# A change to a kernel

A Trainium2 kernel in Tile for eight cores. Each change is traced through the code before it is run; then its result is given, and at the end why.

## The inputs

From the reference program:

~~~python
kernel_name = 'mk_seq_preln_d1_jaxref_r8_80a1b8'
~~~

The reference program's inputs, by name, type and shape, before any split over the cores:

~~~text
L0_attn_x: bfloat16 [8, 512, 128]
L0_attn_Wq: bfloat16 [128, 128]
L0_attn_bq: bfloat16 [128]
L0_attn_Wk: bfloat16 [128, 128]
L0_attn_bk: bfloat16 [128]
L0_attn_Wv: bfloat16 [128, 128]
L0_attn_bv: bfloat16 [128]
L0_attn_Wo: bfloat16 [128, 128]
L0_attn_bo: bfloat16 [128]
L0_ffn_Wr: bfloat16 [8, 128]
L0_ffn_br: bfloat16 [8]
L0_ffn_W1: bfloat16 [8, 512, 128]
L0_ffn_b1: bfloat16 [8, 512]
L0_ffn_W2: bfloat16 [8, 128, 512]
L0_ffn_b2: bfloat16 [8, 128]
L0_ffn_gamma: bfloat16 [128]
L0_ffn_beta: bfloat16 [128]
~~~

## The kernel

This version passes the check below. Lines that stand in the diff are not repeated here, as marked.

~~~python
import contextlib
import numpy as np
import concourse.bass as bass
import concourse.tile as tile
from concourse import mybir
F32 = mybir.dt.float32
BF = mybir.dt.bfloat16
I32 = mybir.dt.int32
U32 = mybir.dt.uint32
ALU = mybir.AluOpType
AF = mybir.ActivationFunctionType
AX = mybir.AxisListType
ET = mybir.EngineType
PSUM = bass.MemoryType.PSUM
# ... lines 15 to 21 stand in the diff
        "L0_attn_x": (m, None, None),
        "L0_ffn_W1": (m, None, None),
# ... lines 24 to 29 stand in the diff
    I = {k[3:]: v for k, v in ins.items()}
    x = I["attn_x"]
    V, G, A, T = nc.vector, nc.gpsimd, nc.scalar, nc.tensor
    tab = np.zeros((128, 280), np.float32)
    tab[:, 0:128] = np.eye(128)
    for p in range(128):
        tab[p, 128 + 8 * (p // 8):128 + 8 * (p // 8) + 8] = 1.0
        tab[p, 256 + p // 8] = 1.0
        tab[p, 272:280] = np.arange(8)
# ... lines 39 to 58 stand in the diff
        cst = cp.tile([128, 280], F32, name="cst")
# ... lines 60 to 66 stand in the diff
        W1s = cp.tile([128, 4, 128], BF, name="W1s")
        nc.sync.dma_start(out=W1s[:], in_=I["ffn_W1"][0].rearrange("(fi p) d -> p fi d", p=128))
        W2s = cp.tile([128, 512], BF, name="W2s")
        nc.sync.dma_start(out=W2s[:], in_=I["ffn_W2"][0])
        b1r = cp.tile([4, 128], BF, name="b1r")
        nc.sync.dma_start(out=b1r[:], in_=I["ffn_b1"][0].rearrange("(fi p) -> fi p", p=128))
        def bcast(name, ap, n):
            t = cp.tile([128, n], BF, name=name)
            nc.sync.dma_start(out=t[:], in_=ap.partition_broadcast(128))
            return t
        bvB = bcast("bvB", I["attn_bv"][:], 128)
        boB = bcast("boB", I["attn_bo"][:], 128)
        wr = cp.tile([8, 128], BF, name="wr")
        nc.sync.dma_start(out=wr[:], in_=I["ffn_Wr"][:, :])
        br = cp.tile([8, 1], BF, name="br")
        nc.sync.dma_start(out=br[:], in_=I["ffn_br"][:].rearrange("(p o) -> p o", o=1))
        b2p = cp.tile([128, 128], BF, name="b2p")
        G.memset(b2p[:], 0.0)
        nc.sync.dma_start(out=b2p[0:8, :], in_=I["ffn_b2"][:, :])
        gammaB = bcast("gammaB", I["ffn_gamma"][:], 128)
        betaB = bcast("betaB", I["ffn_beta"][:], 128)
# ... lines 88 to 95 stand in the diff
        G.memset(onesb[:], 1.0)
        Va = cp.tile([128, 4, 16, 9], BF, name="Va")
        G.memset(Va[:], 1.0)
        mhalf = cp.tile([128, 1], F32, name="mhalf")
        G.memset(mhalf[:], -0.5)
# ... lines 101 to 107 stand in the diff
            t = cp.tile([128, 128], BF, name=f"rbp{i}")
            G.memset(t[:], 0.0)
# ... lines 110 to 249 stand in the diff
                        nm = wk.tile([128, 1], F32, name="snm")
# ... lines 251 to 446 stand in the diff
~~~

## The check

Each version is built for the chip and then run in the instruction-level simulator with its race detector on. The run must end, and the outputs must be finite and agree with the reference within bounds. A version can fail by a data race, a semaphore race, a deadlock, NaN or inf, wrong values, a read of memory that it has not written, or a refusal by the build. The simulator fills memory that was never written with NaN and refuses most reads of bytes that still belong to an earlier tile. Tile gives a tile its slot at its first write; tiles of one tag take their slots in the order in which the code first writes them, while other ready work may be reordered; a deadlock over slots is found when the kernel is built. The race detector takes semaphore waits and drains, with what follows from them, as order. Queue order serves between TensorE's matmuls and transposes, except in the row-tile case below; on another engine it does not order a compute instruction's write after an earlier compute instruction's read, whatever the distance. It also counts as data races, when nothing orders them, two engines on one PSUM bank and 32-partition quadrant, reads included; two matmuls from different row tiles of one tiling mode into one bank and quadrant; and two Pool instructions in which different Q7 cores both read or both write the same 16 partitions, the cores being counted from each operand's start partition. A wait on an engine's compute instruction covers its earlier compute instructions. Most reads of SBUF or PSUM bytes last written under another tensor's name are refused, padding included.

## Change 1, to the kernel above

~~~diff
--- before.py
+++ after.py
@@ -15,7 +15,6 @@
 SCALE = float(1.0 / np.sqrt(8.0))
 EPS = 1e-5
 SAFE = 60.0
-NDV = 6
 def input_shard_spec():
     m = ("core_a", "core_b", "hbm")
     return {
@@ -24,6 +23,57 @@
         "L0_ffn_W2": (m, None, None),
         "L0_ffn_b1": (m, None),
     }
+class Plan:
+    def __init__(self, bufs, t0):
+        self.bufs, self.t0, self.tasks = bufs, t0, []
+    def add(self, eng, dur, fn, deps=(), prio=0, alloc=None):
+        engs = (eng,) if isinstance(eng, str) else eng
+        durs = (dur,) if isinstance(dur, (int, float)) else dur
+        t = dict(engs=engs, durs=durs, fn=fn, deps=list(deps), prio=prio, alloc=alloc, users=[], fin=None, eng=None, n=len(self.tasks))
+        self.tasks.append(t)
+        return t
+    @staticmethod
+    def lat(a, b):
+        if a == b:
+            return 0 if a == "PE" else 130
+        return 200 if a == "PE" else 180 if b == "PE" else 140
+    def run(self):
+        free = {e: self.t0 for e in ("PE", "ACT", "DVE", "POOL", "NET")}
+        held = {c: [] for c in self.bufs}
+        todo = list(self.tasks)
+        while todo:
+            best = None
+            for t in todo:
+                if any(d["fin"] is None for d in t["deps"]):
+                    continue
+                wait = list(t["deps"])
+                if t["alloc"]:
+                    h = held[t["alloc"]]
+                    if len(h) >= self.bufs[t["alloc"]]:
+                        users = h[-self.bufs[t["alloc"]]]["users"]
+                        if any(u["fin"] is None for u in users):
+                            continue
+                        wait += users
+                opt = None
+                for e, d in zip(t["engs"], t["durs"]):
+                    es = free if e == "ALL" else () if e == "NET" else (e,)
+                    s = max([self.t0] + [free[x] for x in es] + [w["fin"] + self.lat(w["eng"], e) for w in wait])
+                    if opt is None or s + d < opt[1]:
+                        opt = (s, s + d, e)
+                key = (opt[0], t["prio"], t["n"])
+                if best is None or key < best[0]:
+                    best = (key, t, opt)
+            assert best is not None, [t["n"] for t in todo]
+            _, t, (s, f, e) = best
+            t["fin"], t["eng"], t["start"] = f, e, s
+            for x in (list(free) if e == "ALL" else (e,)):
+                free[x] = f
+            if t["alloc"]:
+                held[t["alloc"]].append(t)
+            todo.remove(t)
+        self.end = max(free.values())
+        for t in sorted(self.tasks, key=lambda t: (t["start"], t["n"])):
+            t["fn"](t)
 def kernel(tc, ins, outs):
     nc = tc.nc
     out = outs[0]
@@ -39,20 +89,17 @@
     tab_d = nc.inline_tensor(tab, name="tabd")
     with contextlib.ExitStack() as st:
         cp = st.enter_context(tc.tile_pool(name="const", bufs=1))
-        wk = st.enter_context(tc.tile_pool(name="work", bufs=2))
-        wk3 = st.enter_context(tc.tile_pool(name="work3", bufs=3))
-        wp = st.enter_context(tc.tile_pool(name="wprob", bufs=3))
-        scp = st.enter_context(tc.tile_pool(name="scp", bufs=2, space=PSUM))
-        hpp = st.enter_context(tc.tile_pool(name="hpp", bufs=1, space=PSUM))
+        wk = st.enter_context(tc.tile_pool(name="work", bufs=4))
+        wk3 = st.enter_context(tc.tile_pool(name="work3", bufs=4))
+        wp = st.enter_context(tc.tile_pool(name="wprob", bufs=8))
+        scp = st.enter_context(tc.tile_pool(name="scp", bufs=3, space=PSUM))
+        hpp = st.enter_context(tc.tile_pool(name="hpp", bufs=2, space=PSUM))
         mip = st.enter_context(tc.tile_pool(name="mip", bufs=1, space=PSUM))
         pvp = st.enter_context(tc.tile_pool(name="pvp", bufs=1, space=PSUM))
         yp = st.enter_context(tc.tile_pool(name="yp", bufs=1, space=PSUM))
-        def sct():
-            return scp.tile([128, 2, 512], F32, name="sc", tag="sc")
-        def hpt(name, shape=(128, 512), dt=F32):
-            return hpp.tile(list(shape), dt, name=name, tag="h")
-        def mit(name, shape=(128, 512), dt=F32):
-            return mip.tile(list(shape), dt, name=name, tag="m")
+        pools = {"s": scp, "h": hpp, "m": mip, "v": pvp, "y": yp}
+        def pt_(cls, name, shape=(128, 512), dt=F32):
+            return pools[cls].tile(list(shape), dt, name=name, tag=cls)
         A.preload_act_table_set("natural_log_exp_and_others")
         x_sb = cp.tile([128, 4, 128], BF, name="x_sb")
         nc.sync.dma_start(out=x_sb[:], in_=x[0].rearrange("(p c) d -> p c d", p=128))
@@ -60,7 +107,7 @@
         nc.scalar.dma_start(out=cst[:], in_=tab_d[:, :])
         wsm = cp.tile([128, 4, 128], BF, name="wsm")
         for i, n in enumerate(["Wq", "Wk", "Wv", "Wo"]):
-            (nc.sync if i < 2 else nc.scalar).dma_start(out=wsm[:, i, :], in_=I["attn_" + n][:, :])
+            (nc.sync if i == 0 else nc.scalar).dma_start(out=wsm[:, i, :], in_=I["attn_" + n][:, :])
         bqk = cp.tile([128, 2], BF, name="bqk")
         nc.sync.dma_start(out=bqk[:, 0:1], in_=I["attn_bq"][:].rearrange("(p o) -> p o", o=1))
         nc.sync.dma_start(out=bqk[:, 1:2], in_=I["attn_bk"][:].rearrange("(p o) -> p o", o=1))
@@ -88,8 +135,11 @@
         identf = cst[:, 0:128]
         hmask = cst[:, 256:272]
         iota8 = cst[:, 272:280]
-        Kz = cp.tile([128, 16, 512], BF, name="Kz")
-        V.memset(Kz[:, NDV:, :], 0.0)
+        warm = cp.tile([128, 512], BF, name="warm")
+        V.memset(warm[:], 0.0)
+        pd = pt_("y", "pd")
+        for _ in range(11):
+            T.matmul(pd[:], lhsT=warm[:, 0:128], rhs=warm[:], start=True, stop=True)
         epst = cp.tile([128, 1], F32, name="epst")
         G.memset(epst[:], EPS)
         onesb = cp.tile([128, 128], BF, name="onesb")
@@ -101,7 +151,7 @@
         econst = cp.tile([128, 1], F32, name="econst")
         G.memset(econst[:], float(np.e))
         xas, rbps = [], []
-        for i in range(2):
+        for i in range(4):
             t = cp.tile([128, 128], F32, name=f"xa{i}")
             G.memset(t[:, 127:128], 1.0)
             xas.append(t)
@@ -110,140 +160,73 @@
             rbps.append(t)
         aslow = cp.tile([128, 4, 16, 8], BF, name="aslow")
         G.memset(aslow[:], 0.0)
+        Kzs = [cp.tile([128, 512], BF, name=f"Kz{h}") for h in range(16)]
         ybufs = [cp.tile([128, 128], BF, name=f"yb{c}") for c in range(4)]
         everys = [cp.tile([128, 8, 128], BF, name=f"every{c}") for c in range(4)]
-        wown = cp.tile([128, 2, 512], BF, name="wown")
+        wown = [cp.tile([128, 512], BF, name=f"wown{i}") for i in range(2)]
         W1T = cp.tile([128, 8, 512], BF, name="W1T")
         W2T = cp.tile([128, 8, 512], BF, name="W2T")
         cc = st.enter_context(tc.collective(replica_groups=[list(range(8))], shared_outs=[W1T[:], W2T[:]] + [e[:] for e in everys], sems=6))
         def share(i, dst, src):
             cc.remote_dma_broadcast_einops(dst, src, remote_sem=cc.sems[i], repeat="R p f -> S p R f")
             cc.wait_inc(cc.sems[i], 16, acquire=[dst])
+        st1 = cp.tile([128, 4, 6], F32, name="st1")
+        mv1 = cp.tile([128, 4, 2], F32, name="mv1")
+        rs1 = cp.tile([128, 4], F32, name="rs1")
+        xn = cp.tile([128, 4, 128], BF, name="xn")
         identb = cp.tile([128, 128], BF, name="identb")
-        V.tensor_copy(out=identb[:], in_=identf)
-        pw = hpt("pw", (128, 4, 128), BF)
+        bqkf = cp.tile([128, 2], F32, name="bqkf")
+        WT = cp.tile([128, 4, 128], BF, name="WT")
+        xnT = cp.tile([128, 512], BF, name="xnT")
+        for a in range(2):
+            cs = slice(2 * a, 2 * a + 2)
+            for c in (2 * a, 2 * a + 1):
+                V.bn_stats(out=st1[:, c, :], in_=x_sb[:, c, :])
+            for c in (2 * a, 2 * a + 1):
+                V.bn_aggr(out=mv1[:, c, :], in_=st1[:, c, :])
+            A.activation(rs1[:, cs], mv1[:, cs, 1], AF.Ln, bias=epst[:])
+            A.activation(rs1[:, cs], rs1[:, cs], AF.Exp, scale=-0.5)
+            if a == 0:
+                V.tensor_copy(out=identb[:], in_=identf)
+                G.tensor_copy(out=bqkf[:], in_=bqk[:])
+        pw = pt_("h", "pw", (128, 4, 128), BF)
         for i in range(4):
             T.transpose(pw[:, i, :], wsm[:, i, :], identb[:])
-        WT = cp.tile([128, 4, 128], BF, name="WT")
         A.copy(WT[:], pw[:])
-        bqkf = cp.tile([128, 2], F32, name="bqkf")
-        G.tensor_copy(out=bqkf[:], in_=bqk[:])
-        st1 = cp.tile([128, 4, 6], F32, name="st1")
-        mv1 = cp.tile([128, 4, 2], F32, name="mv1")
-        for c in range(4):
-            V.bn_stats(out=st1[:, c, :], in_=x_sb[:, c, :])
-        for c in range(4):
-            V.bn_aggr(out=mv1[:, c, :], in_=st1[:, c, :])
-        rs1 = cp.tile([128, 4], F32, name="rs1")
-        A.activation(rs1[:], mv1[:, :, 1], AF.Ln, bias=epst[:])
-        A.activation(rs1[:], rs1[:], AF.Exp, scale=-0.5)
-        xn = cp.tile([128, 4, 128], BF, name="xn")
-        for c in range(4):
-            V.tensor_scalar(out=xn[:, c, :], in0=x_sb[:, c, :], scalar1=mv1[:, c, 0:1], scalar2=rs1[:, c:c + 1], op0=ALU.subtract, op1=ALU.mult)
-        px = mit("px", (128, 512), BF)
-        for c in range(4):
-            T.transpose(px[:, c * 128:(c + 1) * 128], xn[:, c, :], identb[:])
-        xnT = cp.tile([128, 512], BF, name="xnT")
-        V.tensor_copy(out=xnT[:], in_=px[:])
-        pk = yp.tile([128, 512], F32, name="pk", tag="y")
-        T.matmul(pk[:], lhsT=WT[:, 1, :], rhs=xnT[:], start=True, stop=True)
-        pq = pvp.tile([128, 512], F32, name="pq", tag="pv")
-        T.matmul(pq[:], lhsT=WT[:, 0, :], rhs=xnT[:], start=True, stop=True)
+        for a in range(2):
+            px = pt_("hm"[a], "px", (128, 256), BF)
+            for c in (2 * a, 2 * a + 1):
+                V.tensor_scalar(out=xn[:, c, :], in0=x_sb[:, c, :], scalar1=mv1[:, c, 0:1], scalar2=rs1[:, c:c + 1], op0=ALU.subtract, op1=ALU.mult)
+                T.transpose(px[:, 128 * (c % 2):128 * (c % 2) + 128], xn[:, c, :], identb[:])
+            V.tensor_copy(out=xnT[:, 256 * a:256 * a + 256], in_=px[:])
+        pk = pt_("s", "pk")
+        pq = pt_("s", "pq")
+        for a in range(2):
+            s = slice(256 * a, 256 * a + 256)
+            T.matmul(pk[:, s], lhsT=WT[:, 1, :], rhs=xnT[:, s], start=True, stop=True)
+            T.matmul(pq[:, s], lhsT=WT[:, 0, :], rhs=xnT[:, s], start=True, stop=True)
         KT = cp.tile([128, 512], BF, name="KT")
         A.activation(KT[:], pk[:], AF.Identity, bias=bqkf[:, 1:2])
         QT = cp.tile([128, 512], BF, name="QT")
         V.tensor_scalar(out=QT[:], in0=pq[:], scalar1=bqkf[:, 0:1], scalar2=None, op0=ALU.add)
-        for h in range(NDV):
-            V.tensor_scalar(out=Kz[:, h, :], in0=KT[:], scalar1=hmask[:, h:h + 1], scalar2=None, op0=ALU.mult)
-        for h in range(NDV, 16):
-            nc.sync.dma_start(out=Kz[8 * h:8 * h + 8, h, :], in_=KT[8 * h:8 * h + 8, :])
-        xb = cp.tile([128, 4, 128], F32, name="xb")
-        G.tensor_tensor(out=xb[:], in0=x_sb[:], in1=boB[:].unsqueeze(1).to_broadcast([128, 4, 128]), op=ALU.add)
         W1p = cp.tile([128, 4, 128], BF, name="W1p")
         WrT = cp.tile([128, 8], F32, name="WrT")
         blkb = cp.tile([128, 128], BF, name="blkb")
         qsq = cp.tile([128, 2, 512], BF, name="qsq")
         unsafe_i = cp.tile([128, 1], I32, name="unsafe_i")
-        def setup():
-            pvv = mit("pvv", (128, 4, 128))
-            for c in range(4):
-                T.matmul(pvv[:, c, :], lhsT=xnT[:, c * 128:(c + 1) * 128], rhs=WT[:, 2, :], start=True, stop=True)
-            V.tensor_tensor(out=Va[:, :, :, 0:8], in0=pvv[:].rearrange("p c (h e) -> p c h e", e=8),
-                            in1=bvB[:].rearrange("p (h e) -> p h e", e=8).unsqueeze(1).to_broadcast([128, 4, 16, 8]), op=ALU.add)
-            G.tensor_tensor(out=W1p[:, :, 0:127], in0=W1s[:, :, 0:127], in1=W1s[:, :, 127:128].to_broadcast([128, 4, 127]), op=ALU.subtract)
-            pb1 = hpt("pb1", (128, 4), BF)
-            T.transpose(pb1[:], b1r[:], identb[0:4, 0:4])
-            V.tensor_copy(out=W1p[:, :, 127], in_=pb1[:])
-            yield
-            p2 = mit("p2", (128, 4, 128), BF)
-            for i in range(4):
-                T.transpose(p2[:, i, :], W2s[:, 128 * i:128 * i + 128], identb[:])
-            V.tensor_copy(out=wown[:, 1, :], in_=p2[:].rearrange("p i f -> p (i f)"))
-            share(1, W2T[:], wown[:, 1, :])
-            yield
-            p1 = hpt("p1", (128, 4, 128), BF)
-            for i in range(4):
-                T.transpose(p1[:, i, :], W1p[:, i, :], identb[:])
-            V.tensor_copy(out=wown[:, 0, :], in_=p1[:].rearrange("p i f -> p (i f)"))
-            share(0, W1T[:], wown[:, 0, :])
-            yield
-            G.tensor_copy(out=blkb[:], in_=cst[:, 128:256])
-            G.tensor_tensor(out=qsq[:, 0, :], in0=QT[:], in1=QT[:], op=ALU.mult)
-            G.tensor_tensor(out=qsq[:, 1, :], in0=KT[:], in1=KT[:], op=ALU.mult)
-            wrp = cp.tile([8, 128], F32, name="wrp")
-            wrf = cp.tile([8, 128], F32, name="wrf")
-            G.tensor_copy(out=wrf[:], in_=wr[:])
-            G.tensor_scalar(out=wrp[:, 0:127], in0=wrf[:, 0:127], scalar1=wrf[:, 127:128], scalar2=None, op0=ALU.subtract)
-            G.tensor_copy(out=wrp[:, 127:128], in_=br[:])
-            yield
-            yield
-            yield
-            yield
-            nmx = cp.tile([128, 2], F32, name="nmx")
-            for i in range(2):
-                pn = mit("pn")
-                T.matmul(pn[:], lhsT=blkb[:], rhs=qsq[:, i, :], start=True, stop=True)
-                V.reduce_max(out=nmx[:, i:i + 1], in_=pn[:], axis=AX.X)
-                yield
-            sfl = cp.tile([128, 1], BF, name="sfl")
-            V.tensor_tensor(out=nmx[:, 0:1], in0=nmx[:, 0:1], in1=nmx[:, 1:2], op=ALU.mult)
-            V.tensor_scalar(out=sfl[:], in0=nmx[:, 0:1], scalar1=(SAFE / SCALE) ** 2, scalar2=None, op0=ALU.is_le)
-            yield
-            pf = mit("pf")
-            T.matmul(pf[:, 0:1], lhsT=onesb[:], rhs=sfl[:], start=True, stop=True)
-            V.tensor_scalar(out=unsafe_i[:], in0=pf[:, 0:1], scalar1=127.5, scalar2=None, op0=ALU.is_lt)
-            pwr = hpt("pwr", (128, 8))
-            T.transpose(pwr[:], wrp[:], identf[0:8, 0:8])
-            V.tensor_copy(out=WrT[:], in_=pwr[:])
-        S = {}
-        def score(u):
-            c, p = divmod(u, 8)
-            t = sct()
-            for i in range(2):
-                for kt in range(4):
-                    T.matmul(t[:, i, kt * 128:(kt + 1) * 128], lhsT=Kz[:, 2 * p + i, kt * 128:(kt + 1) * 128], rhs=QT[:, c * 128:(c + 1) * 128], start=True, stop=True)
-            S[u] = t
-        def expo(u):
-            P = wp.tile([128, 2, 512], BF, name="P")
-            A.activation(P[:], S[u][:], AF.Exp, scale=SCALE)
-            S[u] = P
-        PV = {}
-        def pvmm(u):
-            c, p = divmod(u, 8)
-            P = S.pop(u)
-            if p == 0:
-                PV[c] = pvp.tile([128, 16, 9], F32, name="pv", tag="pv")
-            for i in range(2):
-                for kt in range(4):
-                    T.matmul(PV[c][:, 2 * p + i, :], lhsT=P[:, i, kt * 128:(kt + 1) * 128], rhs=Va[:, kt, 2 * p + i, :], start=(kt == 0), stop=(kt == 3))
-        def slow():
+        xb = cp.tile([128, 4, 128], F32, name="xb")
+        nmx = cp.tile([128, 2], F32, name="nmx")
+        wrp = cp.tile([8, 128], F32, name="wrp")
+        wrf = cp.tile([8, 128], F32, name="wrf")
+        sfl = cp.tile([128, 1], BF, name="sfl")
+        def slow(_):
             fl = nc.values_load(unsafe_i[0:1, 0:1], min_val=0, max_val=1, skip_runtime_bounds_check_because="0/1 flag")
             with tc.If(fl != 0):
                 with tc.For_i(0, 16, 1) as h:
                     Ks = wk.tile([128, 512], BF, name="sKz")
                     V.tensor_scalar(out=Ks[:], in0=KT[:], scalar1=hmask[:, bass.ds(h, 1)], scalar2=None, op0=ALU.mult)
                     for c in range(4):
-                        s = hpt("ss")
+                        s = pt_("h", "ss")
                         T.matmul(s[:], lhsT=QT[:, c * 128:(c + 1) * 128], rhs=Ks[:], start=True, stop=True)
                         m = wk.tile([128, 1], F32, name="sm")
                         V.reduce_max(out=m[:], in_=s[:], axis=AX.X)
@@ -251,196 +234,235 @@
                         V.tensor_scalar(out=nm[:], in0=m[:], scalar1=-SCALE, scalar2=None, op0=ALU.mult)
                         Ps = wk.tile([128, 512], BF, name="sP")
                         A.activation(Ps[:], s[:], AF.Exp, scale=SCALE, bias=nm[:])
-                        pt = mit("spt", (128, 4, 128), BF)
+                        pt = pt_("m", "spt", (128, 4, 128), BF)
                         for kt in range(4):
                             T.transpose(pt[:, kt, :], Ps[:, kt * 128:(kt + 1) * 128], identb[:])
                         PT = wk.tile([128, 4, 128], BF, name="sPT")
                         V.tensor_copy(out=PT[:], in_=pt[:])
-                        o = mit("so", (128, 9))
+                        o = pt_("m", "so", (128, 9))
                         for kt in range(4):
                             T.matmul(o[:], lhsT=PT[:, kt, :], rhs=Va[:, kt, bass.ds(h, 1), :].rearrange("p o k -> p (o k)"), start=(kt == 0), stop=(kt == 3))
                         r = wk.tile([128, 1], F32, name="sr")
                         V.reciprocal(r[:], o[:, 8:9])
                         V.tensor_scalar(out=aslow[:, c, bass.ds(h, 1), :].rearrange("p o k -> p (o k)"), in0=o[:, 0:8], scalar1=r[:], scalar2=None, op0=ALU.mult)
-        def rsqrt(o, var, on_act):
-            t = wk.tile([128, 1], F32, name="rst")
-            if on_act:
-                A.activation(t[:], var, AF.Ln, bias=epst[:])
-                A.activation(o, t[:], AF.Exp, scale=-0.5)
+        plan = Plan({"s": 3, "h": 2, "m": 1, "v": 1, "y": 1, "P": 8, "hs": 4}, 0)
+        add = plan.add
+        downs = []
+        EITHER, RELU, WCP = ("DVE", "ACT"), (600, 480), (335, 480)
+        H = {}
+        def ps(key, cls, *a, **k):
+            H[key] = pt_(cls, key[0] if isinstance(key, tuple) else key, *a, **k)
+            return H[key]
+        masks = []
+        for h in range(16):
+            masks.append(add("DVE", 265, lambda _, h=h: V.tensor_scalar(out=Kzs[h][:], in0=KT[:], scalar1=hmask[:, h:h + 1], scalar2=None, op0=ALU.mult), prio=-1 + h * 0.4))
+        def f_pvv(_):
+            pvv = ps("pvv", "m", (128, 4, 128))
+            for c in range(4):
+                T.matmul(pvv[:, c, :], lhsT=xnT[:, c * 128:(c + 1) * 128], rhs=WT[:, 2, :], start=True, stop=True)
+        def f_va(_):
+            V.tensor_tensor(out=Va[:, :, :, 0:8], in0=H["pvv"][:].rearrange("p c (h e) -> p c h e", e=8),
+                            in1=bvB[:].rearrange("p (h e) -> p h e", e=8).unsqueeze(1).to_broadcast([128, 4, 16, 8]), op=ALU.add)
+        t_pvv = add("PE", 264, f_pvv, prio=1, alloc="m")
+        t_va = add("DVE", 602, f_va, [t_pvv], prio=0.5)
+        t_pvv["users"] = [t_va]
+        def f_w1p(_):
+            G.tensor_tensor(out=W1p[:, :, 0:127], in0=W1s[:, :, 0:127], in1=W1s[:, :, 127:128].to_broadcast([128, 4, 127]), op=ALU.subtract)
+        def f_pb1(_):
+            pb1 = ps("pb1", "h", (128, 4), BF)
+            T.transpose(pb1[:], b1r[:], identb[0:4, 0:4])
+        def f_tr(i):
+            def f(_):
+                p = ps("pt%d" % i, "h", (128, 4, 128), BF)
+                for j in range(4):
+                    T.transpose(p[:, j, :], W1p[:, j, :] if i == 0 else W2s[:, 128 * j:128 * j + 128], identb[:])
+            return f
+        def cpy(t, out, in_):
+            if t["eng"] == "DVE":
+                V.tensor_copy(out=out, in_=in_)
             else:
-                V.tensor_scalar(out=t[:], in0=var, scalar1=EPS, scalar2=None, op0=ALU.add)
-                G.tensor_tensor(out=o, in0=t[:], in1=mhalf[:], op=ALU.pow)
-        D = {}
-        ready = []
-        def post(c, last):
-            pv = PV.pop(c)
-            rec = wk.tile([128, 16], F32, name="rec")
-            V.reciprocal(rec[:], pv[:, :, 8])
-            at = wk.tile([128, 16, 8], BF, name="at")
-            V.tensor_tensor(out=at[:], in0=pv[:, :, 0:8], in1=rec[:].unsqueeze(2).to_broadcast([128, 16, 8]), op=ALU.mult)
-            atf = at[:].rearrange("p h e -> p (h e)")
-            V.copy_predicated(atf, unsafe_i[:].to_broadcast([128, 128]), aslow[:, c].rearrange("p h e -> p (h e)"))
-            yield
-            pt = mit("pt", (128, 128), BF)
-            T.transpose(pt[:], atf, identb[:])
-            aT = wk.tile([128, 128], BF, name="aT")
-            V.tensor_copy(out=aT[:], in_=pt[:])
-            yield
-            po = mit("po", (128, 128))
-            T.matmul(po[:], lhsT=aT[:], rhs=WT[:, 3, :], start=True, stop=True)
-            x1 = wk.tile([128, 128], F32, name="x1")
-            V.tensor_tensor(out=x1[:], in0=po[:], in1=xb[:, c, :], op=ALU.add)
-            s6 = wk.tile([128, 6], F32, name="s6")
-            V.bn_stats(out=s6[:], in_=x1[:])
-            mv = wk.tile([128, 2], F32, name="mv")
-            V.bn_aggr(out=mv[:], in_=s6[:])
-            rs = wk.tile([128, 1], F32, name="rs")
-            rsqrt(rs[:], mv[:, 1:2], last)
-            if not last:
-                yield
-                yield
-            xa = xas[c % 2]
-            V.tensor_scalar(out=xa[:, 0:127], in0=x1[:, 0:127], scalar1=mv[:, 0:1], scalar2=rs[:], op0=ALU.subtract, op1=ALU.mult)
-            xn2 = wk.tile([128, 128], F32, name="xn2")
-            G.tensor_scalar(out=xn2[:], in0=x1[:], scalar1=mv[:, 0:1], scalar2=rs[:], op0=ALU.subtract, op1=ALU.mult)
-            x1b = wk.tile([128, 128], F32, name="x1b")
-            G.tensor_tensor(out=x1b[:], in0=x1[:], in1=betaB[:], op=ALU.add)
-            yield
-            pxa = mit("pxa", (128, 128))
-            T.transpose(pxa[:], xa[:], identf)
-            xaT = wk.tile([128, 128], F32, name="xaT")
-            V.tensor_copy(out=xaT[:], in_=pxa[:])
-            xaTb = wk.tile([128, 128], BF, name="xaTb")
-            (A.copy if last else G.tensor_copy)(xaTb[:], xaT[:])
-            yield
-            pl = mit("pl", (128, 8))
-            T.matmul(pl[:], lhsT=xaT[:], rhs=WrT[:], start=True, stop=True)
-            lg = wk.tile([128, 8], F32, name="lg")
-            V.tensor_copy(out=lg[:], in_=pl[:])
-            mx = wk.tile([128, 8], F32, name="mx")
-            V.max(out=mx[:], in_=lg[:])
-            nd = wk.tile([128, 1], F32, name="nd")
-            V.tensor_tensor(out=nd[:], in0=mx[:, 1:2], in1=mx[:, 0:1], op=ALU.subtract)
-            w = wk.tile([128, 2], F32, name="w")
-            ex = wk.tile([128, 1], F32, name="ex")
+                A.copy(out, in_)
+        t_w1p = add("POOL", 1105, f_w1p, prio=1)
+        t_xb = add("POOL", 990, lambda _: G.tensor_tensor(out=xb[:], in0=x_sb[:], in1=boB[:].unsqueeze(1).to_broadcast([128, 4, 128]), op=ALU.add), prio=9)
+        t_pb1 = add("PE", 13, f_pb1, prio=2, alloc="h")
+        t_pb1c = add("DVE", 70, lambda _: V.tensor_copy(out=W1p[:, :, 127], in_=H["pb1"][:]), [t_pb1], prio=2)
+        t_pb1["users"] = [t_pb1c]
+        for i in (1, 0):
+            t = add("PE", 264, f_tr(i), [t_w1p, t_pb1c] if i == 0 else [], prio=2, alloc="h")
+            t2 = add(EITHER, WCP, lambda t, i=i: cpy(t, wown[i][:], H["pt%d" % i][:].rearrange("p i f -> p (i f)")), [t], prio=2)
+            t["users"] = [t2]
+            t_sh = add("POOL", 150, lambda _, i=i: share(i, (W1T if i == 0 else W2T)[:], wown[i][:]), [t2], prio=0)
+            H["sh", i] = add("NET", 5500, lambda _: None, [t_sh])
+        t_bk = add("POOL", 230, lambda _: G.tensor_copy(out=blkb[:], in_=cst[:, 128:256]), prio=3)
+        rm = []
+        for i in range(2):
+            t_q = add("POOL", 1107, lambda _, i=i: G.tensor_tensor(out=qsq[:, i, :], in0=(QT, KT)[i][:], in1=(QT, KT)[i][:], op=ALU.mult), prio=3)
+            t_pn = add("PE", 264, lambda _, i=i: T.matmul(ps(("pn", i), "m")[:], lhsT=blkb[:], rhs=qsq[:, i, :], start=True, stop=True), [t_bk, t_q], prio=3, alloc="m")
+            t_rm = add("DVE", 600, lambda _, i=i: V.reduce_max(out=nmx[:, i:i + 1], in_=H["pn", i][:], axis=AX.X), [t_pn], prio=3)
+            t_pn["users"] = [t_rm]
+            rm.append(t_rm)
+        t = add("DVE", 70, lambda _: V.tensor_tensor(out=nmx[:, 0:1], in0=nmx[:, 0:1], in1=nmx[:, 1:2], op=ALU.mult), rm, prio=3)
+        t = add("DVE", 70, lambda _: V.tensor_scalar(out=sfl[:], in0=nmx[:, 0:1], scalar1=(SAFE / SCALE) ** 2, scalar2=None, op0=ALU.is_le), [t], prio=3)
+        t_pf = add("PE", 13, lambda _: T.matmul(ps("pf", "m")[:, 0:1], lhsT=onesb[:], rhs=sfl[:], start=True, stop=True), [t], prio=3, alloc="m")
+        t_uns = add("DVE", 66, lambda _: V.tensor_scalar(out=unsafe_i[:], in0=H["pf"][:, 0:1], scalar1=127.5, scalar2=None, op0=ALU.is_lt), [t_pf], prio=3)
+        t_pf["users"] = [t_uns]
+        def f_wr(_):
+            G.tensor_copy(out=wrf[:], in_=wr[:])
+            G.tensor_scalar(out=wrp[:, 0:127], in0=wrf[:, 0:127], scalar1=wrf[:, 127:128], scalar2=None, op0=ALU.subtract)
+            G.tensor_copy(out=wrp[:, 127:128], in_=br[:])
+        t_wr = add("POOL", 1200, f_wr, prio=4)
+        t_pwr = add("PE", 13, lambda _: T.transpose(ps("pwr", "m", (128, 8))[:], wrp[:], identf[0:8, 0:8]), [t_wr], prio=4, alloc="m")
+        t_wrT = add("DVE", 73, lambda _: V.tensor_copy(out=WrT[:], in_=H["pwr"][:]), [t_pwr], prio=4)
+        t_pwr["users"] = [t_wrT]
+        def f_score(c, h):
+            def f(_):
+                s = ps(("sc", c, h), "s", (128, 4, 128))
+                for kt in range(4):
+                    T.matmul(s[:, kt, :], lhsT=Kzs[h][:, kt * 128:(kt + 1) * 128], rhs=QT[:, c * 128:(c + 1) * 128], start=True, stop=True)
+            return f
+        def f_exp(c, h):
+            def f(_):
+                P = H["P", c, h] = wp.tile([128, 4, 128], BF, name="P")
+                A.activation(P[:], H["sc", c, h][:], AF.Exp, scale=SCALE)
+            return f
+        def f_pv(c, h):
+            def f(_):
+                if h == 0:
+                    ps(("pv", c), "v", (128, 16, 9))
+                for kt in range(4):
+                    T.matmul(H["pv", c][:, h, :], lhsT=H["P", c, h][:, kt, :], rhs=Va[:, kt, h, :], start=(kt == 0), stop=(kt == 3))
+            return f
+        def chain(c, last):
+            N = {}
+            p0 = 1 + c * 0.01
+            def tile_(n, shape, dt=F32, pool=wk):
+                N[n] = pool.tile(list(shape), dt, name=n)
+                return N[n]
+            def dve(dur, fn, deps, prio=p0):
+                return add("DVE", dur, lambda _: fn(), deps, prio)
+            pvt = H["t_pv", c]
+            t_rec = dve(165, lambda: V.reciprocal(tile_("rec", (128, 16))[:], H["pv", c][:, :, 8]), [pvt])
+            t_at = dve(202, lambda: V.tensor_tensor(out=tile_("at", (128, 16, 8), BF)[:], in0=H["pv", c][:, :, 0:8], in1=N["rec"][:].unsqueeze(2).to_broadcast([128, 16, 8]), op=ALU.mult), [t_rec])
+            H["t_pv0", c]["users"] = [t_rec, t_at]
+            t_cp = dve(202, lambda: V.copy_predicated(N["at"][:].rearrange("p h e -> p (h e)"), unsafe_i[:].to_broadcast([128, 128]), aslow[:, c].rearrange("p h e -> p (h e)")), [t_at, H["slow"]])
+            def pe(dur, fn, deps, cls="m", prio=p0):
+                return add("PE", dur, lambda _: fn(), deps, prio, alloc=cls)
+            t_pt = pe(66, lambda: T.transpose(ps(("pt", c), "m", (128, 128), BF)[:], N["at"][:].rearrange("p h e -> p (h e)"), identb[:]), [t_cp])
+            t_aT = dve(131, lambda: V.tensor_copy(out=tile_("aT", (128, 128), BF)[:], in_=H["pt", c][:]), [t_pt])
+            t_pt["users"] = [t_aT]
+            t_po = pe(66, lambda: T.matmul(ps(("po", c), "m", (128, 128))[:], lhsT=N["aT"][:], rhs=WT[:, 3, :], start=True, stop=True), [t_aT])
+            t_x1 = dve(202, lambda: V.tensor_tensor(out=tile_("x1", (128, 128))[:], in0=H["po", c][:], in1=xb[:, c, :], op=ALU.add), [t_po, t_xb])
+            t_po["users"] = [t_x1]
+            def ln(xname, pre, dep):
+                t = dve(202, lambda: V.bn_stats(out=tile_(pre + "s6", (128, 6))[:], in_=N[xname][:]), [dep])
+                t_mv = dve(75, lambda: V.bn_aggr(out=tile_(pre + "mv", (128, 2))[:], in_=N[pre + "s6"][:]), [t])
+                if last:
+                    t = add("ACT", 188, lambda _: A.activation(tile_(pre + "rt", (128, 1))[:], N[pre + "mv"][:, 1:2], AF.Ln, bias=epst[:]), [t_mv], -1)
+                    t = add("ACT", 94, lambda _: A.activation(tile_(pre + "rs", (128, 1))[:], N[pre + "rt"][:], AF.Exp, scale=-0.5), [t], -1)
+                else:
+                    t = dve(69, lambda: V.tensor_scalar(out=tile_(pre + "rt", (128, 1))[:], in0=N[pre + "mv"][:, 1:2], scalar1=EPS, scalar2=None, op0=ALU.add), [t_mv])
+                    t = add("POOL", 505, lambda _: G.tensor_tensor(out=tile_(pre + "rs", (128, 1))[:], in0=N[pre + "rt"][:], in1=mhalf[:], op=ALU.pow), [t], 0)
+                return t_mv, t
+            _, t_rs = ln("x1", "a", t_x1)
+            xa = xas[c]
+            t_xa = dve(256, lambda: V.tensor_scalar(out=xa[:, 0:127], in0=N["x1"][:, 0:127], scalar1=N["amv"][:, 0:1], scalar2=N["ars"][:], op0=ALU.subtract, op1=ALU.mult), [t_rs])
+            t_xn2 = add("POOL", 763, lambda _: G.tensor_scalar(out=tile_("xn2", (128, 128))[:], in0=N["x1"][:], scalar1=N["amv"][:, 0:1], scalar2=N["ars"][:], op0=ALU.subtract, op1=ALU.mult), [t_rs], 3)
+            t_x1b = add("POOL", 381, lambda _: G.tensor_tensor(out=tile_("x1b", (128, 128))[:], in0=N["x1"][:], in1=betaB[:], op=ALU.add), [t_x1], 4)
+            t_pxa = pe(130, lambda: T.transpose(ps(("pxa", c), "m", (128, 128))[:], xa[:], identf), [t_xa])
+            t_xaT = dve(198, lambda: V.tensor_copy(out=tile_("xaT", (128, 128))[:], in_=H["pxa", c][:]), [t_pxa])
+            t_xaTb = add("ACT" if last else "POOL", 200 if last else 230, lambda t: (A.copy if last else G.tensor_copy)(tile_("xaTb", (128, 128), BF)[:], N["xaT"][:]), [t_xaT], 0)
+            t_pxa["users"] = [t_xaT]
+            t_pl = pe(30, lambda: T.matmul(ps(("pl", c), "m", (128, 8))[:], lhsT=N["xaT"][:], rhs=WrT[:], start=True, stop=True), [t_xaT, t_wrT])
+            t_lg = dve(73, lambda: V.tensor_copy(out=tile_("lg", (128, 8))[:], in_=H["pl", c][:]), [t_pl])
+            t_pl["users"] = [t_lg]
+            t_mx = dve(77, lambda: V.max(out=tile_("mx", (128, 8))[:], in_=N["lg"][:]), [t_lg])
+            t_nd = dve(69, lambda: V.tensor_tensor(out=tile_("nd", (128, 1))[:], in0=N["mx"][:, 1:2], in1=N["mx"][:, 0:1], op=ALU.subtract), [t_mx])
             if last:
-                A.activation(ex[:], nd[:], AF.Exp)
+                t_ex = add("ACT", 94, lambda _: A.activation(tile_("ex", (128, 1))[:], N["nd"][:], AF.Exp), [t_nd], -1)
             else:
-                G.tensor_tensor(out=ex[:], in0=econst[:], in1=nd[:], op=ALU.pow)
-            ix = wk.tile([128, 8], U32, name="ix")
-            V.max_index(out=ix[:], in_max=mx[:], in_values=lg[:])
-            ixf = wk.tile([128, 2], F32, name="ixf")
-            V.tensor_copy(out=ixf[:], in_=ix[:, 0:2])
-            if not last:
-                yield
-                yield
-            e1 = wk.tile([128, 1], F32, name="e1")
-            V.tensor_scalar(out=e1[:], in0=ex[:], scalar1=1.0, scalar2=None, op0=ALU.add)
-            V.reciprocal(w[:, 0:1], e1[:])
-            V.tensor_tensor(out=w[:, 1:2], in0=w[:, 0:1], in1=ex[:], op=ALU.mult)
-            r0 = wk.tile([128, 8], F32, name="r0")
-            V.tensor_scalar(out=r0[:], in0=iota8, scalar1=ixf[:, 0:1], scalar2=w[:, 0:1], op0=ALU.is_equal, op1=ALU.mult)
-            r1 = wk.tile([128, 8], F32, name="r1")
-            V.tensor_scalar(out=r1[:], in0=iota8, scalar1=ixf[:, 1:2], scalar2=w[:, 1:2], op0=ALU.is_equal, op1=ALU.mult)
-            rbp = rbps[c % 2]
-            V.tensor_tensor(out=rbp[:, 0:8], in0=r0[:], in1=r1[:], op=ALU.add)
-            yield
-            xr = wk.tile([128, 8, 128], BF, name="xr")
-            for g in range(2):
-                pr = mit("pr", (128, 4, 128))
+                t_ex = add("POOL", 505, lambda _: G.tensor_tensor(out=tile_("ex", (128, 1))[:], in0=econst[:], in1=N["nd"][:], op=ALU.pow), [t_nd], 0)
+            t_ix = dve(77, lambda: V.max_index(out=tile_("ix", (128, 8), U32)[:], in_max=N["mx"][:], in_values=N["lg"][:]), [t_mx])
+            t_ixf = dve(70, lambda: V.tensor_copy(out=tile_("ixf", (128, 2))[:], in_=N["ix"][:, 0:2]), [t_ix])
+            t_e1 = dve(69, lambda: V.tensor_scalar(out=tile_("e1", (128, 1))[:], in0=N["ex"][:], scalar1=1.0, scalar2=None, op0=ALU.add), [t_ex])
+            t_w0 = dve(75, lambda: V.reciprocal(tile_("w0", (128, 1))[:], N["e1"][:]), [t_e1])
+            t_w1 = dve(69, lambda: V.tensor_tensor(out=tile_("w1", (128, 1))[:], in0=N["w0"][:], in1=N["ex"][:], op=ALU.mult), [t_w0])
+            t_r0 = dve(194, lambda: V.tensor_scalar(out=tile_("r0", (128, 8))[:], in0=iota8, scalar1=N["ixf"][:, 0:1], scalar2=N["w0"][:], op0=ALU.is_equal, op1=ALU.mult), [t_ixf, t_w0])
+            t_r1 = dve(194, lambda: V.tensor_scalar(out=tile_("r1", (128, 8))[:], in0=iota8, scalar1=N["ixf"][:, 1:2], scalar2=N["w1"][:], op0=ALU.is_equal, op1=ALU.mult), [t_ixf, t_w1])
+            rbp = rbps[c]
+            t_rb = dve(77, lambda: V.tensor_tensor(out=rbp[:, 0:8], in0=N["r0"][:], in1=N["r1"][:], op=ALU.add), [t_r0, t_r1])
+            def f_pr(g):
+                if g == 0:
+                    N["xr"] = [wk.tile([128, 4, 128], BF, name=f"xr{i}") for i in range(2)]
+                pr = ps(("pr", c, g), "m", (128, 4, 128))
                 for i in range(4):
                     e = 4 * g + i
                     T.matmul(pr[:, i, :], lhsT=rbp[:, e:e + 1].to_broadcast([128, 128]), rhs=identb[:], start=True, stop=True)
-                V.tensor_tensor(out=xr[:, 4 * g:4 * g + 4, :], in0=pr[:], in1=xaTb[:].unsqueeze(1).to_broadcast([128, 4, 128]), op=ALU.mult)
-                yield
-            D[c] = (xr, xn2, x1b, rbp)
-            ready.append(ffn(c, last))
-        tail = [False]
-        def ffn(c, last):
-            xr, xn2, x1b, rbp = D[c]
-            hs = {}
-            Y = yp.tile([128, 128], F32, name="Y", tag="y")
-            rT = wk.tile([128, 128], BF, name="rT")
-            def down(e):
-                h = hs.pop(e)
-                for i in range(4):
-                    T.matmul(Y[:], lhsT=h[:, i, :], rhs=W2T[:, e, 128 * i:128 * i + 128], start=(e == 0 and i == 0), stop=False, skip_group_check=True)
+            t_xr = []
+            for g in range(2):
+                t_pr = pe(270, lambda g=g: f_pr(g), [t_rb])
+                t = dve(602, lambda g=g: V.tensor_tensor(out=N["xr"][g][:], in0=H["pr", c, g][:], in1=N["xaTb"][:].unsqueeze(1).to_broadcast([128, 4, 128]), op=ALU.mult), [t_pr, t_xaTb])
+                t_pr["users"] = [t]
+                t_xr.append(t)
+            q0 = 4 + c * 0.1
+            t_prt = pe(66, lambda: T.transpose(ps(("prt", c), "m", (128, 128), BF)[:], rbp[:], identb[:]), [t_rb], prio=q0)
+            t_rT = dve(131, lambda: V.tensor_copy(out=tile_("rT", (128, 128), BF)[:], in_=H["prt", c][:]), [t_prt], prio=q0)
+            t_prt["users"] = [t_rT]
+            def f_b2():
+                ps(("Y", c), "y", (128, 128))
+                T.matmul(H["Y", c][:], lhsT=N["rT"][:], rhs=b2p[:], start=True, stop=False, skip_group_check=True)
+            t_b2 = pe(66, f_b2, [t_rT], "y", q0)
+            prev = t_b2
             for e in range(8):
-                if tail[0]:
-                    hp = sct()[:, e % 2, :]
-                else:
-                    hp = hpt("hp")[:]
-                for i in range(4):
-                    T.matmul(hp[:, 128 * i:128 * i + 128], lhsT=W1T[:, e, 128 * i:128 * i + 128], rhs=xr[:, e, :], start=True, stop=True)
-                hs[e] = wk3.tile([128, 4, 128], BF, name="hs")
-                if e % 2 == 1 if tail[0] else e % 4 == 3:
-                    A.activation(hs[e][:].rearrange("p i t -> p (i t)"), hp, AF.Relu)
-                else:
-                    V.tensor_scalar(out=hs[e][:].rearrange("p i t -> p (i t)"), in0=hp, scalar1=0.0, scalar2=None, op0=ALU.max)
-                yield
-                if e > 0:
-                    down(e - 1)
-                if e == 1:
-                    prt = mit("prt", (128, 128), BF)
-                    T.transpose(prt[:], rbp[:], identb[:])
-                    V.tensor_copy(out=rT[:], in_=prt[:])
-                yield
-            T.matmul(Y[:], lhsT=rT[:], rhs=b2p[:], start=False, stop=False, skip_group_check=True)
-            down(7)
-            yield
-            z = wk.tile([128, 128], F32, name="z")
-            V.tensor_tensor(out=z[:], in0=Y[:], in1=xn2[:], op=ALU.add)
-            s6 = wk.tile([128, 6], F32, name="s6b")
-            V.bn_stats(out=s6[:], in_=z[:])
-            mv = wk.tile([128, 2], F32, name="mvb")
-            V.bn_aggr(out=mv[:], in_=s6[:])
-            rs = wk.tile([128, 1], F32, name="rsb")
-            rsqrt(rs[:], mv[:, 1:2], last)
-            zc = wk.tile([128, 128], F32, name="zc")
-            V.scalar_tensor_tensor(out=zc[:], in0=z[:], scalar=mv[:, 0:1], in1=gammaB[:], op0=ALU.subtract, op1=ALU.mult)
-            if not last:
-                yield
-                yield
-            V.scalar_tensor_tensor(out=ybufs[c][:], in0=zc[:], scalar=rs[:], in1=x1b[:], op0=ALU.mult, op1=ALU.add)
-            share(2 + c, everys[c][:], ybufs[c][:])
-            nc.sync.dma_start(out=out[:, :, :].rearrange("b (p c) d -> c p b d", p=128)[c], in_=everys[c][:])
-        gens = {"setup": None, "post": None, "ffn": None}
-        def step(k):
-            if k == "ffn" and gens[k] is None and ready:
-                gens[k] = ready.pop(0)
-            g = gens[k]
-            if g is None:
-                return
-            try:
-                next(g)
-            except StopIteration:
-                gens[k] = None
-        NU = 32
-        gens["setup"] = setup()
-        with tc.manual_schedule(engines={ET.PE, ET.DVE, ET.Activation}):
-            score(0)
-            for s in range(NU + 1):
-                if s + 1 < NU:
-                    score(s + 1)
-                if s < NU:
-                    expo(s)
-                step("setup")
-                step("post")
-                step("ffn")
-                if s > 0:
-                    pvmm(s - 1)
-                    if s % 8 == 0:
-                        while gens["setup"]:
-                            step("setup")
-                        if s == 8:
-                            slow()
-                        while gens["post"]:
-                            step("post")
-                        gens["post"] = post(s // 8 - 1, s == NU)
-                step("setup")
-                step("post")
-                step("ffn")
-            tail[0] = True
-            while any(gens.values()) or ready:
-                step("post")
-                step("ffn")
+                cls = "s" if e in H["tail", c] else "h"
+                def f_up(e=e, cls=cls):
+                    hp = ps(("hp", c, e), cls, (128, 4, 128))
+                    for i in range(4):
+                        T.matmul(hp[:, i, :], lhsT=W1T[:, e, 128 * i:128 * i + 128], rhs=N["xr"][e // 4][:, e % 4, :], start=True, stop=True)
+                def f_relu(t, e=e):
+                    hs = wk3.tile([128, 4, 128], BF, name="hs")
+                    N["hs", e] = hs
+                    if t["eng"] == "DVE":
+                        V.tensor_scalar(out=hs[:], in0=H["hp", c, e][:], scalar1=0.0, scalar2=None, op0=ALU.max)
+                    else:
+                        A.activation(hs[:], H["hp", c, e][:], AF.Relu)
+                def f_down(e=e):
+                    for i in range(4):
+                        T.matmul(H["Y", c][:], lhsT=N["hs", e][:, i, :], rhs=W2T[:, e, 128 * i:128 * i + 128], start=False, stop=(e == 7 and i == 3), skip_group_check=True)
+                back = [downs[-4]] if len(downs) >= 4 else []
+                t_up = pe(270, f_up, [t_xr[e // 4], H["sh", 0]] + back + H["s_done"] * (cls == "s"), cls, q0 + 0.01 * e + 0.005)
+                t_re = add(EITHER, RELU, f_relu, [t_up], 2 + q0 + 0.01 * e, alloc="hs")
+                t_up["users"] = [t_re]
+                t_dn = add("PE", 270, lambda _, f=f_down: f(), [t_re, prev, H["sh", 1]], q0 + 0.01 * e)
+                t_re["users"] = [t_dn]
+                downs.append(t_dn)
+                prev = t_dn
+            t_z = dve(202, lambda: V.tensor_tensor(out=tile_("z", (128, 128))[:], in0=H["Y", c][:], in1=N["xn2"][:], op=ALU.add), [prev, t_xn2])
+            t_b2["users"] = [t_z]
+            t_mv, t_rs = ln("z", "b", t_z)
+            t_zc = dve(263, lambda: V.scalar_tensor_tensor(out=tile_("zc", (128, 128))[:], in0=N["z"][:], scalar=N["bmv"][:, 0:1], in1=gammaB[:], op0=ALU.subtract, op1=ALU.mult), [t_mv])
+            t_y = dve(263, lambda: V.scalar_tensor_tensor(out=ybufs[c][:], in0=N["zc"][:], scalar=N["brs"][:], in1=N["x1b"][:], op0=ALU.mult, op1=ALU.add), [t_zc, t_rs, t_x1b])
+            def f_out(_):
+                share(2 + c, everys[c][:], ybufs[c][:])
+                nc.sync.dma_start(out=out[:, :, :].rearrange("b (p c) d -> c p b d", p=128)[c], in_=everys[c][:])
+            add("POOL", 150, f_out, [t_y], 0)
+        H["s_done"] = []
+        H["tail", 0], H["tail", 1], H["tail", 2], H["tail", 3] = (), (), (1, 3, 4, 6), (1, 3, 4, 6)
+        for c in range(4):
+            prev_pv = None
+            for h in range(16):
+                u = 16 * c + h
+                t_s = add("PE", 270, f_score(c, h), [masks[h]], prio=-3 + u * 0.001, alloc="s")
+                t_e = add("ACT", 480, f_exp(c, h), [t_s], prio=-2, alloc="P")
+                t_s["users"] = [t_e]
+                t_v = add("PE", 102, f_pv(c, h), [t_e, t_va] + ([prev_pv] if prev_pv else []), prio=0.5, alloc="v" if h == 0 else None)
+                t_e["users"] = [t_v]
+                if h == 0:
+                    H["t_pv0", c] = t_v
+                prev_pv = t_v
+            H["t_pv", c] = prev_pv
+            H["s_done"] = [t_e]
+        H["slow"] = add("ALL", 1000, slow, [t_uns, H["t_pv", 0]], prio=0)
+        for c in range(4):
+            chain(c, c == 3)
+        with tc.manual_schedule(engines={ET.PE, ET.DVE, ET.Activation, ET.Pool}):
+            plan.run()
~~~

### Trace

1. Hunks in order.
   - `NDV` is removed, and a Python list scheduler `Plan` is added.
   - Pools: `wk` bufs 2→4, `wk3` 3→4, `wp` 3→8, `scp` 3, `hpp` 2. One helper `pt_` uses the tag equal to the class.
   - Wk moves to the scalar DMA queue.
   - `Kz` is replaced by sixteen tiles `Kzs[h]`. There is a new `warm` tile with 11 matmuls into `pd` (class y).
   - `xas`/`rbps` go from 2 to 4, and `wown` is split in two.
   - LayerNorm 1 and the x transpose are done in halves. `pk`/`pq` move to class s.
   - The generators become plan tasks: masks, `Va`, shares, norm test, scores, four chains, `slow`.
   - `ET.Pool` joins `manual_schedule`.

2. PSUM banks. Old: 2 two-bank tiles = 4, plus 1+1+1+1 = 8. New: s 3 × [128,512] fp32 (one bank each), h 2, m 1, v 1, y 1 = 8. `px` (128,256) bf16 and `pv` (16·9·4 = 576 B) fit in one bank. The Trainium skill gives 8 banks, so it is exactly full and legal.

3. SBUF. `Kzs` takes 16·1 KiB, as `Kz` did. `P` goes from 3·2 KiB to 8·1 KiB. The `wk` names come to roughly 10 KiB per slot, so 4 slots are about 40 KiB. W1T, W2T and `everys` are 24 KiB. This is far below 208 KiB.

4. Prologue writers. `warm` is written by `V.memset(warm[:], 0.0)` before the matmuls. `pd` is never read, and the next y tile, `Y`, begins with `start=True`. `identb` is written in the trip a = 0, before the `pw` transposes. `rs1[:, cs]` for a=0 covers columns 0:2 and for a=1 columns 2:4, each from the `mv1` rows aggregated in the same trip. `px` a=0 is in h (second slot beside `pw`), a=1 in m. Each copies 256 columns to its half of `xnT`. `pk` and `pq` each get two column halves with `start=True, stop=True`. The second start clears only bits and nothing adds later, so the first half's data stays.

5. Scores. `Kzs[h]` is written whole by DVE as `KT` times `hmask[:, h:h+1]`, so every partition is defined without the old memset and DMAs. `t_s` depends on `masks[h]`. Score (c,h) writes s[:, kt, :] = keys × queries. `f_pv` uses that as lhsT against `Va[:, kt, h, :]`, the same algebra as before. Heads in one `pv` bank run in sequence through `prev_pv`, so a later head's start flag clears no open group.

6. Does emission order ever put a reader before its writer? Tasks are emitted by `(t["start"], t["n"])`. A dependent starts at or after its dependency's `fin`, and every duration is positive, so it sorts strictly later. The remaining question is missing dependencies.
   - `t_x1` has `t_po, t_xb`. `t_pl` has `t_xaT, t_wrT`. `t_cp` has `H["slow"]`, itself after `t_uns`.
   - `f_up` has the `xr` half and `sh 0`. `f_down` has `t_re`, `prev`, `sh 1`. `t_z` has `prev, t_xn2`.
   - `t_y` has `t_zc, t_rs, t_x1b`. `f_tr(0)` has both writers of `W1p`.
   - `N["xr"]` is made at g = 0. Both g tasks share dependencies and prio, so the smaller n goes first.
   None is missing.

7. Slots against a build deadlock. `run` lets an alloc go only if the users of the tile `bufs` back are finished, so those accessors are emitted first. All s, h, m, v and y allocs are PE tasks, which never share a start. For v the users are `t_rec, t_at`; `t_cp` touches only `at`. For y the user is `t_z`; for P, `t_v`; for hs, `t_dn`. Two hs allocs on DVE and ACT could share a start and swap by n, but both slots' users are finished by that start, so a swap still finds them released.

8. Names in `wk`. Each chain writes each of its names once, four chains use four slots, and none is reused. `xas[c]` and `rbps[c]` are now private to each chain; the memsets cover column 127 of `xa` and all of `rbp`.

9. `slow` allocates `ss` (h) and `spt`, `so` (m) but has no `alloc`. Could it land between an m writer and its DVE reader? With one m slot that would be a cycle: the inner tile waits for a reader placed after the block. It is eligible only after `t_pv` of chunk 0, which needs 16 masks and 16 exps at 480, past about 8000 in plan time.
   - Setup users of m are pvv, pn0, pn1, pf and pwr. Pool runs w1p 1105, bk 230, two qsq of 1107, shares 300 and wr 1200, about 5050 in all; pwr also waits for the m slot until pn1's reader is done, so it and its copy likely end later than that, but before 8000.
   - h users pb1 and the W2 transpose have no dependencies, and the W1 transpose comes from w1p at 1105 and `t_pb1c`; all end early.
   - Every later m user starts at `t_pt`, behind `t_cp` and thus behind `slow`. Every h user needs `t_xr`, also behind it.
   So h and m are idle at the block by dependency and by a wide margin. Open s, v and P tiles are not touched inside it.

10. Can the plan itself get stuck at its `assert`? Ups carry `back = [downs[-4]]`, so at most four hidden tiles are outstanding. Downs follow `prev`. For c = 2 and 3 the s-class ups wait for the last exp, which depends on no chain beyond `t_at`, and that does not need `slow`. A stuck order could come if chain c+1 took the one y slot before chain c, since its ups wait for downs of chain c. This is unlikely, though not computed in full.

11. Pool pinned with the shares. All eight cores run the same deterministic plan, with W2T's share first because W1's needs `t_w1p`. Each core sends before it waits. `W1T`, `W2T` and `everys` have no access before their share, so nothing local holds back a peer's write. One semaphore per share remains (0, 1, 2+c).

12. Accumulation in `Y`. `f_b2` now starts with `start=True, stop=False`, and the downs use `start=False`, the last one `stop` at e = 7, i = 3. No other tile is in that bank until `t_z`. `rT` rows 8 to 127 are zero by the memset and `b2p` is fully defined, so the bias is right.

13. Engine legality. Pool operands are all SBUF (`xaT`, `x1`, `qsq`, `wrf`). The PSUM readers are DVE and ACT. Each DVE op has at most one PSUM tensor input, as in `H["po", c]` with `xb`. PSUM bf16 writes are PE transposes of even unit-step runs: 4 columns for pb1, 128 elsewhere.

14. Weighing. No certain fault was found. The riskiest new access is `slow` taking m and h slots without the plan's knowledge; `[t_at, H["slow"]]` on `t_cp` closes it for the chains, by keeping all their m and h users behind the block, and the setup's are clear of it by step 9. What is left is the unseen Pool pinning around the collective and the plan's assert. The forecast is a pass.

Verdict before the run: it passes the check (chance of passing: 80 in 100).

### Result

The version passed the check.

## Why change 1 passed

A near version deadlocked:

~~~text
concourse.bass_interp.DeadlockException: Deadlock detected!
Tile at_912 (needed by I-913, InstTensorTensor from kernel.py::345) is waiting for a slot of tag 'at' (without tag= or offset=, a tile's tag is its name) of pool 'work' (bufs=2); all of that tag's slots are held by at_550, at_731.
Tile pv_919 (needed by I-920, InstMatmult from kernel.py::333) is waiting for a slot of tag 'v' of pool 'pvp' (bufs=1); all of that tag's slots are held by pv_738.
If the tiles on a line above must be live at the same time, raise bufs= for their tag or give some of them another tag.
[cut]
~~~

From that version to this one:

~~~diff
--- before.py
+++ after.py
@@ -90,5 +90,5 @@
     with contextlib.ExitStack() as st:
         cp = st.enter_context(tc.tile_pool(name="const", bufs=1))
-        wk = st.enter_context(tc.tile_pool(name="work", bufs=2))
+        wk = st.enter_context(tc.tile_pool(name="work", bufs=4))
         wk3 = st.enter_context(tc.tile_pool(name="work3", bufs=4))
         wp = st.enter_context(tc.tile_pool(name="wprob", bufs=8))
@@ -152,5 +152,5 @@
         G.memset(econst[:], float(np.e))
         xas, rbps = [], []
-        for i in range(2):
+        for i in range(4):
             t = cp.tile([128, 128], F32, name=f"xa{i}")
             G.memset(t[:, 127:128], 1.0)
@@ -365,5 +365,5 @@
                 return t_mv, t
             _, t_rs = ln("x1", "a", t_x1)
-            xa = xas[c % 2]
+            xa = xas[c]
             t_xa = dve(256, lambda: V.tensor_scalar(out=xa[:, 0:127], in0=N["x1"][:, 0:127], scalar1=N["amv"][:, 0:1], scalar2=N["ars"][:], op0=ALU.subtract, op1=ALU.mult), [t_rs])
             t_xn2 = add("POOL", 763, lambda _: G.tensor_scalar(out=tile_("xn2", (128, 128))[:], in0=N["x1"][:], scalar1=N["amv"][:, 0:1], scalar2=N["ars"][:], op0=ALU.subtract, op1=ALU.mult), [t_rs], 3)
@@ -389,5 +389,5 @@
             t_r0 = dve(194, lambda: V.tensor_scalar(out=tile_("r0", (128, 8))[:], in0=iota8, scalar1=N["ixf"][:, 0:1], scalar2=N["w0"][:], op0=ALU.is_equal, op1=ALU.mult), [t_ixf, t_w0])
             t_r1 = dve(194, lambda: V.tensor_scalar(out=tile_("r1", (128, 8))[:], in0=iota8, scalar1=N["ixf"][:, 1:2], scalar2=N["w1"][:], op0=ALU.is_equal, op1=ALU.mult), [t_ixf, t_w1])
-            rbp = rbps[c % 2]
+            rbp = rbps[c]
             t_rb = dve(77, lambda: V.tensor_tensor(out=rbp[:, 0:8], in0=N["r0"][:], in1=N["r1"][:], op=ALU.add), [t_r0, t_r1])
             def f_pr(g):
~~~

The easiest place to break was the slots that `plan.run()` does not count. `Plan` knows only the classes in `{"s": 3, "h": 2, "m": 1, "v": 1, "y": 1, "P": 8, "hs": 4}`; a tile made by `tile_` from `wk` has no `alloc`, so the plan may emit chunk 2's `at` while chunks 0 and 1 still have accessors of theirs to come.

`wk = st.enter_context(tc.tile_pool(name="work", bufs=4))` keeps this right: four chains each make one tile of each name, so no chain waits for another's release.

The near version has `bufs=2`. Its message shows a third `at` refused with both slots held by `at_550` and `at_731`, and a `pv` waiting behind it: the only reads of `pv` are those that write `rec` and `at`, so the v slot is not released either. Likely `t_cp`, which waits for `H["slow"]` and is, with the transpose `t_pt` behind it, a late accessor of `at`, was placed after that third `at` for an earlier chunk; the message does not name it. With the engines in manual order, the later release cannot move ahead.

The `xas[c]` and `rbps[c]` lines remove reuse that the plan likewise does not model; they are fixed `const` tiles, and the message names no slot of theirs.

On a chip. No chip run of this version is shown, and a pass in the simulator leaves that open.

The trace in hindsight. The forecast was right. Step 8 decided it: "four chains use four slots, and none is reused", though it did not say that the plan ignores `wk` slots or that fewer would deadlock.

No step of the trace is shown to be false. Step 9's "about 5050 in all" is 1105 + 230 + 2·1107 + 300 + 1200 = 5049. It rightly leaves out `t_xb`, 990, which like `t_wr` has no dependencies, so the two always have the same earliest start and prio 9 puts `t_xb` behind prio 4. Its "past about 8000" rests on 16·480 = 7680 plus start-up, an estimate.

Steps 10 and 14 left the assert open; the pass settles it, and the unseen Pool pinning.

To carry over. When a hand-made schedule replaces Tile's on pinned engines, list every tile tag that the scheduler does not count and check that its `bufs` covers all tiles that can be live in the emitted order.
